# A change to a kernel

A Trainium2 kernel in raw Bass for eight cores. Each change is traced through the code before it is run; then its result is given, and at the end why.

## The inputs

From the reference program:

~~~python
kernel_name = 'mk_recurrent_d2_jaxref_1024_9b3c95'
~~~

The reference program's inputs, by name, type and shape, before any split over the cores:

~~~text
L0_attn_x: float32 [8, 4096, 1024]
L0_attn_Wk: float32 [1024, 1024]
L0_attn_Wv: float32 [1024, 1024]
L0_attn_Wr: float32 [1024, 1024]
L0_attn_Wo: float32 [1024, 1024]
L0_attn_time_decay: float32 [1024]
L0_attn_time_first: float32 [1024]
L0_ffn_w_gate: int32 [3072, 1024]
L0_ffn_w_up: int32 [3072, 1024]
L0_ffn_w_down: int32 [1024, 3072]
L1_attn_guidance_trajectories: float32 [512, 1024]
L1_ffn_weight: float32 [1024, 1024]
~~~

## The kernel

This version passes the check below. Parts that the changes do not touch are left out, as marked.

~~~python
import contextlib
import numpy as np
import ml_dtypes
import concourse.bass as bass
import concourse.mybir as mybir
from concourse.bass_utils import run_bass_kernel_spmd
F32 = mybir.dt.float32
BF16 = mybir.dt.bfloat16
I32 = mybir.dt.int32
AF = mybir.ActivationFunctionType
ALU = mybir.AluOpType
AX = mybir.AxisListType.X
S, D, HID, G = 4096, 1024, 3072, 512
T = 512
NT = T // 128
NCH = S // T
DB = D // 128
HB = HID // 128
GB = G // 128
NU = 28
NR = 4
XO = 8
KVR_BANKS = (6, 7, 0, 1, 2, 3)
def _r(t, pat, **kw):
    return t.rearrange(pat, **kw)
def window_weights():
    W = 8
    def pw(s, k):
        if s - W + k < 0 or s < 1:
            return 0.0
        w = min(s, W)
        j = k - (W - w)
        return 0.1 + 0.9 * j / (w - 1) if w > 1 else 0.1
# ... lines 34 to 44 left out
def build_fused():
    nc = bass.Bass("TRN2", target_bir_lowering=False)
    def dram(name, shape, dt, kind="ExternalInput"):
        return nc.dram_tensor(name, shape, dt, kind=kind).ap()
# ... lines 49 to 54 left out
    tf_c = dram("tf_c", [128, DB], F32)
    guid_d = dram("guid", [G, D], F32)
    wlT_d = dram("wlT", [D, D], F32)
    ident_d = dram("ident", [128, 128], BF16)
    mcat_d = dram("mcat", [128, 256], F32)
    mfirst_d = dram("mfirst", [128, 128], F32)
    ones_d = dram("ones", [128, 128], F32)
    out_d = dram("out", [S, D], F32, "ExternalOutput")
    b_kvr = dram("b_kvr", [8, 128, 3072], BF16, "Internal")
    b_gu = dram("b_gu", [12, 128, 4096], BF16, "Internal")
    b_o = dram("b_o", [2, 128, 4096], BF16, "Internal")
    b_d = dram("b_d", [6, 128, 4096], BF16, "Internal")
    es = contextlib.ExitStack()
    sbt = lambda name, shape, dt: es.enter_context(nc.sbuf_tensor(name, shape, dt))
    ring = [sbt("ring%d" % i, [128, 4096], BF16) for i in range(NR)]
    xbuf = [sbt("xa", [128, NT, D], F32), sbt("xb", [128, NT, D], F32)]
    xn0T = sbt("xn0T", [128, DB, T], BF16)
    kc = [sbt("kc%d" % i, [128, T], BF16) for i in range(2)]
    kvs = sbt("kvs", [128, 8, T], BF16)
    trs = sbt("trs", [128, DB, T], BF16)
    zs = [sbt("zs%d" % i, [128, T], F32) for i in range(2)]
    wkv = [sbt("wkv%d" % i, [128, T], BF16) for i in range(2)]
    h_sb = sbt("h", [128, HB, T], BF16)
    sgt = [sbt("sgt%d" % i, [128, T], BF16) for i in range(2)]
    g0 = [sbt("g0_%d" % i, [128, T], BF16) for i in range(2)]
    t1 = [sbt("t1_%d" % i, [128, T], BF16) for i in range(2)]
    xnt = [sbt("xnt%d" % i, [128, D], BF16) for i in range(2)]
    xn1T = sbt("xn1T", [128, DB, XO + T], BF16)
    eT = sbt("eT", [128, DB, T], BF16)
    dif = sbt("dif", [128, 5, D], BF16)
# ... lines 85 to 104 left out
    mv1 = sbt("mv1", [128, NT, 2], F32)
    rstd0 = sbt("rstd0", [128, NT], F32)
    rstd1 = sbt("rstd1", [128, NT], F32)
# ... lines 108 to 118 left out
    rsum = sbt("rsum", [128, 3], F32)
    gn2 = sbt("gn2", [128, GB], F32)
    ginv = sbt("ginv", [128, GB], F32)
    aw = sbt("aw", [128, DB], F32)
    awsum = sbt("awsum", [128, 1], F32)
    scaleB = sbt("scaleB", [128, 1], F32)
    rscB = sbt("rscB", [128, 1], F32)
    stmp = sbt("stmp", [128, 1], F32)
    ps = es.enter_context(nc.psum_tensor("ps", [128, 8, 512], F32))
    pt = [es_bank for es_bank in (ps[:, 4, :].bitcast(BF16), ps[:, 5, :].bitcast(BF16))]
    names = ["ident", "consts", "wl_in0", "wl_in1", "gu_in", "xin00", "xin01", "xin02", "xin03", "xin10", "xin11", "xin12", "xin13",
             "cl0", "cl1", "cl2", "cl3", "ld0", "ld1", "ld2", "ld3", "wb0", "wb1", "wb2", "wb3", "st0", "st1",
             "x0_tp", "x1_tp", "e_tp", "k_mm", "v_mm", "r_mm", "gate_mm", "up_mm", "o_mm", "du_mm", "dn_mm",
             "den_mm", "dots_mm", "gw_mm", "num_mm", "f1_mm", "g_tp", "tot_mm",
             "apre", "k_ev", "th_ev", "x0_ev", "x1_ev", "m2_a", "w_a", "sg_a", "exp_a", "g1_a", "s_ev", "g0_a",
             "gsq_a", "abs_a", "gt_ev",
             "dpre", "bs0_d", "bn0_d", "ap0_d", "t1_d", "x1_d", "bs1_d", "bn1_d", "ap1_d", "col_d", "kv_d",
             "e_d", "dif_ev", "den_d", "mc_d", "rs_d", "mg_d", "gw_ev", "tg_d", "h_d", "scan_d", "wkv_d", "out_d",
             "gnrm_d", "asum_d", "scl_d", "wp_d", "wl_d",
             "ld_o", "ld_d3", "ld_d5", "ppre", "pstep", "r0_p", "r1_p", "mag_p", "st_p", "x2_p", "ginv_p", "x2_d"]
    q = {n: es.enter_context(nc.semaphore(n)) for n in names}
    xin = [[q["xin%d%d" % (b, j)] for j in range(NT)] for b in range(2)]
    cl = [q["cl%d" % i] for i in range(NR)]
    ld = [q["ld%d" % i] for i in range(NR)]
    wb = [q["wb%d" % i] for i in range(NR)]
    st = [q["st0"], q["st1"]]
    def unit_bf(u):
        if u < 8:
            return b_kvr[u], 3072
        if u < 20:
            return b_gu[u - 8], 4096
        if u in (20, 24):
            return b_o[(u - 20) // 4], 4096
        return b_d[u - 21 if u < 24 else u - 22], 4096
    def unit_in(u):
        if u < 8:
            return w_kvr[u]
        if u < 20:
            return w_gu[u - 8]
        if u in (20, 24):
            return w_o[(u - 20) // 4]
        return w_d[u - 21 if u < 24 else u - 22]
    BF_FROM = (2, 3, 4, 5)
    def wait_landed(e, c, u):
        s = u % NR
        if c < BF_FROM[s]:
            e.wait_ge(cl[s], 16 * (7 * c + u // NR + 1))
        else:
            e.wait_ge(ld[s], 16 * (7 * (c - BF_FROM[s]) + u // NR + 1))
    def wait_written_back(e, c, u):
        s = u % NR
        if c == BF_FROM[s] - 1 and u >= NR:
            e.wait_ge(wb[s], 16 * (u // NR))
        elif c == BF_FROM[s] and u < NR:
            e.wait_ge(wb[s], 16 * 7)
    def wait_consumed(e, n):
        c, u = n // NU, n % NU
        if u < 8:
            e.wait_ge(q["r_mm"], 8 * c + u + 1)
        elif u < 20:
            e.wait_ge(q["up_mm"], 24 * c + 2 * (u - 8) + 2)
        elif u == 20 or u == 24:
            e.wait_ge(q["o_mm"], 8 * c + u - 16)
        elif u == 23 or u == 27:
            e.wait_ge(q["dn_mm"], 8 * c + u - 19)
        else:
            e.wait_ge(q["du_mm"], 4 * c + (u - 20 if u < 24 else u - 22))
    LC = NCH - 1
    DOT_BANKS = (0, 1, 2, 3)
    NUM_BANKS = (4, 0, 4, 6)
    last_g1 = [_r(trs[:, 2 * i:2 * i + 2, :], "p a t -> p (a t)") for i in range(NT)]
    last_gwT = [gwT[:], h_sb[:, 0, :].rearrange("p (g t) -> p g t", g=GB)]
    onesb = _r(gwT[:], "p g t -> p (g t)").bitcast(F32)[:, 0:128]
    xn0_flat = _r(xn0T[:], "p b t -> p (b t)").bitcast(F32)
    last_tg = [tg[0][:], tg[1][:], xn0_flat[:, 0:D], xn0_flat[:, D:2 * D]]
    def xtile(c, j):
        return xbuf[c % 2][:, j, :]
    idle_x = _r(xbuf[(LC + 1) % 2][:], "p j d -> p (j d)").bitcast(BF16)
    last_home = {20: ring[0][:], 21: ring[1][:], 22: ring[2][:], 23: ring[3][:],
                 24: idle_x[:, 0:4096], 25: idle_x[:, 4096:8192], 26: ring[0][:], 27: _r(xn0T[:], "p b t -> p (b t)")}
    last_sem = {24: q["ld_o"], 25: q["ld_d3"], 27: q["ld_d5"]}
    def wait_last_landed(e, u):
        if u in last_sem:
            e.wait_ge(last_sem[u], 16)
        else:
            e.wait_ge(ld[0 if u == 26 else u % NR], 16 * (7 * (LC - BF_FROM[u % NR if u < 24 else 0]) + (7 if u == 26 else 6)))
# ... lines 205 to 210 left out
    def sp(e):
        def load_x(c, j):
            r0 = c * T + j * 128
            e.dma_start(out=xtile(c, j), in_=x_in[r0:r0 + 128, :]).then_inc(xin[c % 2][j], 16)
        def store(t):
            e.wait_ge(q["x2_p"], t + 1)
            e.dma_start(out=out_d[t * 128:(t + 1) * 128, :], in_=tg[t % 2][:]).then_inc(st[t % 2], 16)
        def write_back(c, u):
            if 0 <= c and c == BF_FROM[u % NR] - 1:
                dst, cols = unit_bf(u)
                wait_landed(e, c, u)
                e.dma_start(out=dst, in_=ring[u % NR][:, 0:cols]).then_inc(wb[u % NR], 16)
# ... lines 223 to 239 left out
        def load_last(u):
            src, _ = unit_bf(u)
            sem = last_sem[u] if u in last_sem else ld[0 if u == 26 else u % NR]
            e.dma_start(out=last_home[u], in_=src).then_inc(sem, 16)
# ... lines 244 to 269 left out
        load_last(27)
        e.wait_ge(q["o_mm"], 8 * LC + 4)
        load_last(26)
        for i in range(NT):
            t = 4 * (NCH - 1) + i
            e.wait_ge(q["x2_d"], i + 1)
            e.dma_start(out=out_d[t * 128:(t + 1) * 128, :], in_=last_tg[i]).then_inc(st[t % 2], 16)
        for b in range(2):
            e.wait_ge(st[b], 16 * 16)
    def pool(e):
        steps = [0]
        def fence(ins):
            ins.then_inc(q["pstep"], 1)
            steps[0] += 1
            e.wait_ge(q["pstep"], steps[0])
        def rsqrt(dst, v, n, done):
            y, a = py_[:, 0:n], pa_[:, 0:n]
            fence(e.tensor_tensor(y, v, mhalf[:, 0:n], ALU.pow))
            fence(e.tensor_tensor(a, y, y, ALU.mult))
            fence(e.tensor_tensor(a, a, v, ALU.mult))
            fence(e.tensor_scalar(a, a, -0.5, 1.5, ALU.mult, ALU.add))
            ins = e.tensor_tensor(dst, y, a, ALU.mult)
            if done is None:
                fence(ins)
            else:
                ins.then_inc(q[done], 1)
        def cast(c, u):
            s = u % NR
            if c >= min(NCH, BF_FROM[s]):
                return
            _, cols = unit_bf(u)
            wait_consumed(e, c * NU + u - NR)
            wait_written_back(e, c, u)
            e.dma_start(out=ring[s][:, 0:cols], in_=unit_in(u)).then_inc(cl[s], 16)
        def first_cast(u):
            e.dma_start(out=ring[u][:, 0:3072], in_=unit_in(u)).then_inc(cl[u], 16)
        def ln0_rstd(c, p):
            e.wait_ge(q["bn0_d"], 4 * c + 2 * p + 2)
            fence(e.tensor_scalar(pv_[:, 0:2], mv0[:, 2 * p:2 * p + 2, 1], 1e-5, None, ALU.add))
            rsqrt(rstd0[:, 2 * p:2 * p + 2], pv_[:, 0:2], 2, "r0_p")
        def ln1_rstd(c, p):
            e.wait_ge(q["bn1_d"], 4 * c + 2 * p + 2)
            fence(e.tensor_scalar(pv_[:, 0:2], mv1[:, 2 * p:2 * p + 2, 1], 1e-5, None, ALU.add))
            rsqrt(rstd1[:, 2 * p:2 * p + 2], pv_[:, 0:2], 2, "r1_p")
        def last_rstd(j):
            e.wait_ge(q["bn1_d"], 4 * LC + j + 1)
            fence(e.tensor_scalar(pv_[:, 0:1], mv1[:, j:j + 1, 1], 1e-5, None, ALU.add))
            rsqrt(rstd1[:, j:j + 1], pv_[:, 0:1], 1, "r1_p")
# ... lines 318 to 334 left out
        def window_stats(c):
            if c > 0:
                e.wait_ge(q["den_mm"], c)
                e.wait_ge(q["mg_d"], 4 * c)
                e.tensor_copy(w5[:, 0:1], w5[:, NT:NT + 1])
            e.wait_ge(q["m2_a"], 4 * (c + 1))
# ... lines 341 to 350 left out
        def last_add(c, i):
            t = 4 * c + i
            e.wait_ge(q["tg_d"], t + 1)
            e.tensor_tensor(tg[t % 2][:], tg[t % 2][:], xtile(c, i), ALU.add).then_inc(q["x2_p"], 1)
        def guidance_norms():
            e.wait_ge(q["gsq_a"], 4)
            fence(e.tensor_scalar(pv_[:], gn2[:], 1e-16, None, ALU.max))
            rsqrt(ginv[:], pv_[:], GB, "ginv_p")
# ... lines 359 to 388 left out
    def pe(e):
        def flip(bank, src, done):
            for b in range(DB):
                m = e.transpose(pt[bank][:, b * 128:(b + 1) * 128], src(b), identb[:])
            m.then_inc(q[done], 1)
        def x0_flip(c, j):
            e.wait_ge(q["ap0_d"], 4 * c + j + 1)
            if j >= 2:
                e.wait_ge(q["x0_ev"], 4 * c + j - 1)
            elif c == 1:
                e.wait_ge(q["scl_d"], 3)
                e.wait_ge(q["gt_ev"], 4)
            elif c > 1:
                e.wait_ge(q["gw_ev"], 4 * (c - 2) + j + 3)
            flip(j % 2, lambda b: xnt[j % 2][:, b * 128:(b + 1) * 128], "x0_tp")
        def x1_flip(c, j):
            e.wait_ge(q["ap1_d"], 4 * c + j + 1)
            if j >= 2:
                e.wait_ge(q["x1_ev"], 4 * c + j - 1)
            else:
                e.wait_ge(q["x0_ev"], 4 * (c + 1) + j + 3)
            flip(j % 2, lambda b: xnt[j % 2][:, b * 128:(b + 1) * 128], "x1_tp")
        def e_flip(c, j):
            e.wait_ge(q["e_d"], 4 * c + j + 1)
            if j >= 2:
                e.wait_ge(q["dif_ev"], 4 * c + j - 1)
            else:
                e.wait_ge(q["x1_ev"], 4 * c + j + 3)
            flip(j % 2, lambda b: eT[:, b, j * 128:(j + 1) * 128], "e_tp")
        def last_x1_flip(j):
            e.wait_ge(q["ap1_d"], 4 * LC + j + 1)
            if j > 0:
                e.wait_ge(q["x1_ev"], 4 * LC + j)
            else:
                e.wait_ge(q["gw_ev"], 4 * LC - 1)
            flip(0, lambda b: xnt[j % 2][:, b * 128:(b + 1) * 128], "x1_tp")
        def last_e_flip(j):
            e.wait_ge(q["e_d"], 4 * LC + j + 1)
            if j > 0:
                e.wait_ge(q["dif_ev"], 4 * LC + j)
            else:
                e.wait_ge(q["gw_ev"], 4 * LC)
            flip(1, lambda b: eT[:, b, j * 128:(j + 1) * 128], "e_tp")
        def last_den(p):
            e.wait_ge(q["w_a"], LC + 1 + p)
            if p == 0:
                e.wait_ge(q["g0_a"], 8 * LC + 6)
            else:
                e.wait_ge(q["gw_ev"], 4 * LC + 1)
            o = ps[:, 1 - p, 0:2]
            e.matmul(o, mcat[:, 0:128], w5[:, 1 + 2 * p:3 + 2 * p], start=True, stop=False)
            e.matmul(o, mcat[:, 128:256], w5[:, 2 * p:2 * p + 2], start=False, stop=True).then_inc(q["den_mm"], 1)
        def den(c):
            e.wait_ge(q["w_a"], c + 1)
            e.wait_ge(q["dif_ev"], 4 * c + 4)
            o = ps[:, 5, 0:NT]
            if c == 0:
                e.matmul(o[:, 0:1], mfirst[:], w5[:, 1:2], start=True, stop=True)
                e.matmul(o[:, 1:NT], mcat[:, 0:128], w5[:, 2:NT + 1], start=True, stop=False)
                m = e.matmul(o[:, 1:NT], mcat[:, 128:256], w5[:, 1:NT], start=False, stop=True)
            else:
                e.matmul(o, mcat[:, 0:128], w5[:, 1:NT + 1], start=True, stop=False)
                m = e.matmul(o, mcat[:, 128:256], w5[:, 0:NT], start=False, stop=True)
            m.then_inc(q["den_mm"], 1)
        def dots(c, i, bank):
            if c == LC and i == 0:
                e.wait_ge(q["e_d"], 4 * c + 1)
                e.wait_ge(q["g0_a"], 8 * c + 5)
            elif c == LC and i == 1:
                e.wait_ge(q["e_d"], 4 * c + 2)
                e.wait_ge(q["den_d"], 2 * c + 1)
            elif c == LC:
                e.wait_ge(q["e_d"], 4 * c + i + 1)
                e.wait_ge(q["g0_a"], 8 * c + 5 + i)
            elif i == 0:
                e.wait_ge(q["dif_ev"], 4 * c + 4)
            elif i == 1:
                e.wait_ge(q["den_d"], 2 * c + 1)
            else:
                e.wait_ge(q["gw_ev"], 4 * c + i - 1)
            for b in range(DB):
                m = e.matmul(ps[:, bank, :], eT[:, b, i * 128:(i + 1) * 128], guid_nT[:, b, :],
                             start=(b == 0), stop=(b == DB - 1))
            m.then_inc(q["dots_mm"], 1)
        def f1(c, i, bank):
            t = 4 * c + i
            if c == LC:
                if i > 0:
# ... lines 477 to 479 left out
            elif i > 0:
                e.wait_ge(q["tg_d"], t)
            else:
                e.wait_ge(q["k_ev"], 8 * (c + 1) + 7)
                e.wait_ge(q["kv_d"], 8 * (c + 1) + 7)
            if c == 0 and i == 0:
                e.wait_ge(q["wl_d"], 8)
            e.wait_ge(q["x1_ev"], t + 1)
            for b in range(DB):
                for h2 in range(2):
# ... lines 490 to 492 left out
        def gws(c, i, bank):
            t = 4 * c + i
            e.wait_ge(q["mg_d"], t + 1)
            for gi in range(GB):
                o = ps[:, bank, gi * 128:(gi + 1) * 128]
                m = e.matmul(o, exps[t % 3][:, gi * 128:(gi + 1) * 128], mg[t % 3][:, 0:128],
                             start=True, stop=(t == 0))
                if t > 0:
                    m = e.matmul(o, exps[(t - 1) % 3][:, gi * 128:(gi + 1) * 128],
                                 mg[(t - 1) % 3][:, 128:256], start=False, stop=True)
            m.then_inc(q["gw_mm"], 1)
        def num(c, i, bank):
# ... lines 505 to 507 left out
            elif i == 0:
                e.wait_ge(q["dif_ev"], 4 * c + 4)
                e.wait_ge(q["x1_ev"], 4 * c + 4)
            elif i == 1:
                e.wait_ge(q["den_d"], 2 * c + 3)
                e.wait_ge(q["gw_ev"], 4 * c + 2)
            elif i == 2:
                e.wait_ge(q["tg_d"], 4 * c + 1)
            else:
                e.wait_ge(q["g1_a"], 4 * c + 4)
            w = last_gwT[i % 2] if c == LC else gwT[:]
            e.wait_ge(q["mc_d"], t + 1)
            for h2 in range(2):
                e.matmul(ps[:, bank + h2, :], mc[t % 3][:, 0:128], dif[:, t % 5, h2 * 512:(h2 + 1) * 512],
                         start=True, stop=False)
            if t > 0:
                for h2 in range(2):
                    e.matmul(ps[0:32, bank + h2, :], mc[(t - 1) % 3][:, 128:160],
                             dif[:, (t - 1) % 5, h2 * 512:(h2 + 1) * 512], start=False, stop=False)
            e.wait_ge(q["gw_ev"], t + 1)
            for gi in range(GB):
                for h2 in range(2):
                    m = e.matmul(ps[:, bank + h2, :], w[:, gi, :], guidb[:, gi, h2 * 512:(h2 + 1) * 512],
                                 start=False, stop=(gi == GB - 1))
            m.then_inc(q["num_mm"], 1)
        def kvr(c):
            e.wait_ge(q["x0_ev"], 4 * c + 4)
            for eb in range(DB):
# ... lines 536 to 541 left out
                    elif c > 0 and n < 2:
                        e.wait_ge(q["s_ev"], 8 * c - 1 + n)
                    elif c > 0:
                        e.wait_ge(q["g0_a"], 8 * (c - 1) + 4 + n - 1)
                    for i in range(DB):
                        m = e.matmul(ps[:, KVR_BANKS[n % 6], :], wv[:, k, i, :], xn0T[:, i, :],
                                     start=(i == 0), stop=(i == DB - 1))
                    m.then_inc(q[done], 1)
                if c > 0:
                    if 1 <= eb < 3:
                        x1_flip(c - 1, 2 * eb - 2)
                        x1_flip(c - 1, 2 * eb - 1)
                    elif 3 <= eb < 5:
                        e_flip(c - 1, 2 * eb - 6)
                        e_flip(c - 1, 2 * eb - 5)
        def ug(c):
            for hb in range(HB):
                u = 8 + hb // 2
                if hb % 2 == 0:
                    wait_landed(e, c, u)
                wv = ring[u % NR][:].rearrange("p (b k i e) -> p b k i e", b=2, k=2, i=DB)
                for k, done, evicted in ((0, "gate_mm", "sg_a"), (1, "up_mm", "h_d")):
                    if hb >= 2:
                        e.wait_ge(q[evicted], 24 * c + hb - 1)
                    elif hb == 0 and k == 0:
                        e.wait_ge(q["th_ev"], 8 * c + 7)
                    elif hb == 0:
                        e.wait_ge(q["k_ev"], 8 * c + 8)
                    elif k == 0:
                        e.wait_ge(q["kv_d"], 8 * c + 8)
                    else:
                        e.wait_ge(q["th_ev"], 8 * c + 8)
                    for i in range(DB):
                        m = e.matmul(ps[:, (2 * hb + k) % 4, :], wv[:, hb % 2, k, i, :], xn0T[:, i, :],
                                     start=(i == 0), stop=(i == DB - 1))
                    m.then_inc(q[done], 1)
                if c > 0:
                    i, at = hb // 6, hb % 6
                    if hb == 0:
                        den(c - 1)
                    if at == 0:
                        dots(c - 1, i, 4 + i % 2)
                    elif at == 1:
                        f1(c - 1, i, 6)
                    elif at == 3:
                        gws(c - 1, i, 4 + i % 2)
                    elif at == 4:
                        num(c - 1, i, 6)
                else:
                    if 7 <= hb < 11:
                        gi = hb - 7
                        e.wait_ge(q["gnrm_d"], gi + 1)
                        if gi >= 2:
                            e.wait_ge(q["gt_ev"], gi - 1)
                        else:
                            e.wait_ge(q["x0_ev"], gi + 3)
                        flip(gi % 2, lambda b: xnt[gi % 2][:, b * 128:(b + 1) * 128], "g_tp")
                    elif hb == 22:
                        e.wait_ge(q["gt_ev"], 4)
                        e.wait_ge(q["consts"], 80)
                        e.wait_ge(q["asum_d"], 1)
                        e.matmul(ps[:, 4, 0:1], onesb, awsum[:], start=True, stop=True).then_inc(q["tot_mm"], 1)
        def od(c):
            for h2 in range(2):
                u = 20 + 4 * h2
                wait_landed(e, c, u)
                if h2 == 0:
                    e.wait_ge(q["out_d"], 8 * c + 8)
                wv = ring[u % NR][:].rearrange("p (i e) -> p i e", i=DB)
                for j in range(NT):
# ... lines 612 to 614 left out
                    elif c > 0:
                        e.wait_ge(q["tg_d"], 4 * c)
                    else:
                        e.wait_ge(q["kv_d"], 7)
                        e.wait_ge(q["k_ev"], 7)
                    for i in range(DB):
                        m = e.matmul(ps[:, 6 + j % 2, :], trs[:, i, j * 128:(j + 1) * 128], wv[:, i, :],
                                     start=(i == 0), stop=(i == DB - 1))
                    m.then_inc(q["o_mm"], 1)
                if h2 == 0:
                    e.wait_ge(q["h_d"], 24 * c + 24)
                elif c + 1 < NCH:
                    x0_flip(c + 1, 3)
                for v in range(3):
# ... lines 629 to 631 left out
                    for j in range(NT):
# ... lines 633 to 637 left out
                        if v == 2:
                            m.then_inc(q["dn_mm"], 1)
                        elif j == NT - 1:
                            m.then_inc(q["du_mm"], 1)
                    if h2 == 0 and c + 1 < NCH:
                        x0_flip(c + 1, v)
        def last_od():
            c = LC
            for h2 in range(2):
# ... lines 647 to 650 left out
                for j in range(NT):
                    if h2 == 1 or j >= 2:
                        e.wait_ge(q["s_ev"], 8 * c + 4 * h2 + j - 1)
                    else:
                        e.wait_ge(q["tg_d"], 4 * c)
                    for i in range(DB):
                        m = e.matmul(ps[:, 6 + j % 2, :], trs[:, i, j * 128:(j + 1) * 128], wv[:, i, :],
                                     start=(i == 0), stop=(i == DB - 1))
                    m.then_inc(q["o_mm"], 1)
            e.wait_ge(q["h_d"], 24 * c + 24)
            def down(j, h2, v):
                u = 21 + 4 * h2 + v
                if j == 0:
                    wait_last_landed(e, u)
                elif j >= 2 and v == 0:
                    e.wait_ge(q["g0_a"], 8 * c + 2 * (j - 2) + h2 + 1)
                wv = last_home[u].rearrange("p (b e) -> p b e", b=8)
                for b in range(8):
                    m = e.matmul(ps[:, 2 * (j % 2) + h2, :], h_sb[:, 8 * v + b, j * 128:(j + 1) * 128], wv[:, b, :],
                                 start=(v == 0 and b == 0), stop=(v == 2 and b == 7))
                if v == 2:
                    m.then_inc(q["dn_mm"], 1)
            for j in range(2):
                for h2 in range(2):
# ... lines 675 to 722 left out
    def dve(e):
        def ln0_stats(c, j):
            e.wait_ge(xin[c % 2][j], 16 * (c // 2 + 1))
            e.bn_stats(bst0[:, j, 0:6], xtile(c, j)[:, 0:512])
            e.bn_stats(bst0[:, j, 6:12], xtile(c, j)[:, 512:1024]).then_inc(q["bs0_d"], 1)
            e.wait_ge(q["bs0_d"], 4 * c + j + 1)
            e.bn_aggr(mv0[:, j, :], bst0[:, j, :]).then_inc(q["bn0_d"], 1)
        def ln0_apply(c, j):
            if j >= 2:
                e.wait_ge(q["x0_tp"], 4 * c + j - 1)
            elif c == 1:
                e.wait_ge(q["g_tp"], 4)
            elif c > 1:
                e.wait_ge(q["x1_tp"], 4 * (c - 2) + j + 3)
            e.wait_ge(q["r0_p"], 2 * c + j // 2 + 1)
            e.tensor_scalar(xnt[j % 2][:], xtile(c, j), mv0[:, j, 0:1], rstd0[:, j:j + 1],
                            ALU.subtract, ALU.mult).then_inc(q["ap0_d"], 1)
        def residual(c, h2, j):
            n = 8 * c + 4 * h2 + j
            half = slice(h2 * 512, (h2 + 1) * 512)
            e.wait_ge(q["g0_a"], n + 1)
            e.wait_ge(q["s_ev"], n + 1)
            e.tensor_tensor(t1[j % 2][:], kvs[:, 4 * h2 + j, :], g0[j % 2][:], ALU.mult).then_inc(q["t1_d"], 1)
            e.wait_ge(q["t1_d"], n + 1)
            e.tensor_tensor(xtile(c, j)[:, half], xtile(c, j)[:, half], t1[j % 2][:], ALU.add
                            ).then_inc(q["x1_d"], 1)
            e.wait_ge(q["x1_d"], n + 1)
            e.bn_stats(bst1[:, j, 6 * h2:6 * h2 + 6], xtile(c, j)[:, half]).then_inc(q["bs1_d"], 1)
            if h2 == 1:
                e.wait_ge(q["bs1_d"], n + 1)
                e.bn_aggr(mv1[:, j, :], bst1[:, j, :]).then_inc(q["bn1_d"], 1)
        def last_residual(j, h2):
            c = LC
            n = 8 * c + 2 * j + h2
            half = slice(h2 * 512, (h2 + 1) * 512)
            e.wait_ge(q["g0_a"], n + 1)
            e.wait_ge(q["s_ev"], 8 * c + 4 * h2 + j + 1)
            e.tensor_tensor(t1[h2][:], kvs[:, 4 * h2 + j, :], g0[h2][:], ALU.mult).then_inc(q["t1_d"], 1)
            e.wait_ge(q["t1_d"], n + 1)
            e.tensor_tensor(xtile(c, j)[:, half], xtile(c, j)[:, half], t1[h2][:], ALU.add).then_inc(q["x1_d"], 1)
            e.wait_ge(q["x1_d"], n + 1)
            e.bn_stats(bst1[:, j, 6 * h2:6 * h2 + 6], xtile(c, j)[:, half]).then_inc(q["bs1_d"], 1)
            if h2 == 1:
                e.wait_ge(q["bs1_d"], n + 1)
                e.bn_aggr(mv1[:, j, :], bst1[:, j, :]).then_inc(q["bn1_d"], 1)
        def ln1_apply(c, j):
            if j >= 2:
                e.wait_ge(q["x1_tp"], 4 * c + j - 1)
            elif c < LC:
                e.wait_ge(q["x0_tp"], 4 * (c + 1) + j + 3)
            if c < LC:
                e.wait_ge(q["r1_p"], 2 * c + j // 2 + 1)
            else:
                e.wait_ge(q["r1_p"], 2 * c + j + 1)
            e.tensor_scalar(xnt[j % 2][:], xtile(c, j), mv1[:, j, 0:1], rstd1[:, j:j + 1],
                            ALU.subtract, ALU.mult).then_inc(q["ap1_d"], 1)
        def diffs(c, j):
            e.wait_ge(q["x1_ev"], 4 * c + j + 1)
            a = XO + j * 128
            e.tensor_tensor(eT[:, :, j * 128:(j + 1) * 128], xn1T[:, :, a:a + 128], xn1T[:, :, a - 1:a + 127],
                            ALU.subtract).then_inc(q["e_d"], 1)
        def dif_evict(c, j):
            t = 4 * c + j
            e.wait_ge(q["e_tp"], t + 1)
            e.tensor_copy(dif[:, t % 5, :], pt[j % 2] if c < LC else pt[1]).then_inc(q["dif_ev"], 1)
        def kv(c, eb):
            e.wait_ge(q["k_ev"], 8 * c + eb + 1)
            e.wait_ge(q["v_mm"], 8 * c + eb + 1)
            e.tensor_tensor(kvs[:, eb, :], ps[:, KVR_BANKS[(3 * eb + 1) % 6], :], kc[eb % 2][:], ALU.mult
                            ).then_inc(q["kv_d"], 1)
        def recur(c, eb):
            n = 8 * c + eb
            z = zs[eb % 2]
            e.wait_ge(q["kv_d"], n + 1)
            e.tensor_tensor_scan(z[:], dec[:, eb:eb + 1].broadcast_to([128, T]), kvs[:, eb, :],
                                 zcarry[:, eb:eb + 1], ALU.mult, ALU.add).then_inc(q["scan_d"], 1)
            e.wait_ge(q["scan_d"], n + 1)
            e.scalar_tensor_tensor(wkv[eb % 2][:, 0:1], kvs[:, eb, 0:1], eu[:, eb:eb + 1], zcarry[:, eb:eb + 1],
                                   ALU.mult, ALU.add)
            e.scalar_tensor_tensor(wkv[eb % 2][:, 1:T], kvs[:, eb, 1:T], eu[:, eb:eb + 1], z[:, 0:T - 1],
                                   ALU.mult, ALU.add).then_inc(q["wkv_d"], 1)
            e.wait_ge(q["wkv_d"], n + 1)
            e.tensor_copy(zcarry[:, eb:eb + 1], z[:, T - 1:T])
            e.wait_ge(q["th_ev"], n + 1)
            e.scalar_tensor_tensor(trs[:, eb, :], trs[:, eb, :], 1.0, wkv[eb % 2][:], ALU.add, ALU.mult
                                   ).then_inc(q["out_d"], 1)
        def window_matrix(c, i):
            t = 4 * c + i
            e.wait_ge(q["st_p"], c + 1 if c < LC else c + 1 + i // 2)
            if t >= 3:
                e.wait_ge(q["num_mm"], t - 1)
            if t == 0:
                e.tensor_scalar(mc[0][:, 128:160], mcat[:, 128:160], c1s[:, 0:1], None, ALU.mult)
                e.tensor_scalar(mc[0][:, 0:128], mfirst[:], c1s[:, 0:1], None, ALU.mult).then_inc(q["mc_d"], 1)
            else:
                e.tensor_scalar(mc[t % 3][:], mcat[:, 0:160], c1s[:, i:i + 1], None, ALU.mult).then_inc(q["mc_d"], 1)
        def softmax_matrix(c, i):
            t = 4 * c + i
            e.wait_ge(q["exp_a"], t + 1)
            e.reciprocal(rsum[:, t % 3:t % 3 + 1], sume[:, t % 3:t % 3 + 1]).then_inc(q["rs_d"], 1)
            e.wait_ge(q["rs_d"], t + 1)
            if t >= 3:
                e.wait_ge(q["gw_mm"], t - 1)
            r, c2 = rsum[:, t % 3:t % 3 + 1], c2s[:, i:i + 1]
            if t == 0:
                e.tensor_scalar(mg[0][:, 128:256], mcat[:, 128:256], r, c2, ALU.mult, ALU.mult)
                e.tensor_scalar(mg[0][:, 0:128], mfirst[:], r, c2, ALU.mult, ALU.mult).then_inc(q["mg_d"], 1)
            else:
                e.tensor_scalar(mg[t % 3][:], mcat[:], r, c2, ALU.mult, ALU.mult).then_inc(q["mg_d"], 1)
        def gw_evict(c, i, bank):
            t = 4 * c + i
            e.wait_ge(q["gw_mm"], t + 1)
            if c == LC and i > 0:
                e.wait_ge(q["num_mm"], t - 1)
            elif t > 0:
                e.wait_ge(q["num_mm"], t)
            w = last_gwT[i % 2] if c == LC else gwT[:]
            if c == LC and i == 1:
                e.wait_ge(q["dn_mm"], 8 * NCH)
            e.tensor_copy(w, ps[:, bank, :].rearrange("p (g t) -> p g t", g=GB)).then_inc(q["gw_ev"], 1)
        def last_window_sum(p):
            e.wait_ge(q["den_mm"], LC + 1 + p)
            o = rden[:, 2 * p:2 * p + 2]
            e.tensor_scalar_max(o, ps[:, 1 - p, 0:2], 1e-8).then_inc(q["den_d"], 1)
            e.wait_ge(q["den_d"], 2 * LC + 2 * p + 1)
            e.reciprocal(o, o).then_inc(q["den_d"], 1)
        def window_sum(c):
            e.wait_ge(q["den_mm"], c + 1)
            e.tensor_scalar_max(rden[:], ps[:, 5, 0:NT], 1e-8).then_inc(q["den_d"], 1)
            e.wait_ge(q["den_d"], 2 * c + 1)
            e.reciprocal(rden[:], rden[:]).then_inc(q["den_d"], 1)
        def trajectory(c, i):
            t = 4 * c + i
            e.wait_ge(q["num_mm"], t + 1)
            e.wait_ge(q["g1_a"], t + 1)
            e.wait_ge(q["den_d"], 2 * c + 2)
            if t >= 2:
                e.wait_ge(st[t % 2], 16 * (t // 2))
            e.scalar_tensor_tensor(tg[t % 2][:], _r(ps[:, 6:8, :], "p a b -> p (a b)"), rden[:, i:i + 1], g1[:],
                                   ALU.mult, ALU.mult).then_inc(q["tg_d"], 1)
        def last_trajectory(c, i):
            t = 4 * c + i
            e.wait_ge(q["num_mm"], t + 1)
            e.wait_ge(q["g1_a"], t + 1)
            e.wait_ge(q["den_d"], 2 * c + 2 + 2 * (i // 2))
            if i < 2:
                e.wait_ge(st[t % 2], 16 * (t // 2))
            o = ps[:, NUM_BANKS[i]:NUM_BANKS[i] + 2, :]
            e.scalar_tensor_tensor(last_tg[i], _r(o, "p a b -> p (a b)"), rden[:, i:i + 1], last_g1[i],
                                   ALU.mult, ALU.mult).then_inc(q["tg_d"], 1)
            e.wait_ge(q["tg_d"], t + 1)
            e.tensor_tensor(last_tg[i], last_tg[i], xtile(c, i), ALU.add).then_inc(q["x2_d"], 1)
        def kvr(c):
            if c > 0:
                L = c - 1
                if L > 0:
                    e.tensor_copy(xn1T[:, :, XO - 1:XO], xn1T[:, :, XO + T - 1:XO + T]).then_inc(q["col_d"], 1)
                for j in range(3):
                    residual(L, 1, j)
                ln1_apply(L, 0)
                residual(L, 1, 3)
                ln1_apply(L, 1)
            if c == 0:
                for eb in range(DB):
                    kv(c, eb)
                return
            kv(c, 0)
            ln1_apply(L, 2)
            ln1_apply(L, 3)
            kv(c, 1)
            diffs(L, 0)
            diffs(L, 1)
            kv(c, 2)
            diffs(L, 2)
            diffs(L, 3)
            kv(c, 3)
            dif_evict(L, 0)
            dif_evict(L, 1)
            kv(c, 4)
            dif_evict(L, 2)
            dif_evict(L, 3)
            for eb in range(5, DB):
                kv(c, eb)
        def ug(c):
            L = c - 1
            for hb in range(HB):
                n = 24 * c + hb
                e.wait_ge(q["sg_a"], n + 1)
                e.wait_ge(q["up_mm"], n + 1)
                e.tensor_tensor(h_sb[:, hb, :], ps[:, (2 * hb + 1) % 4, :], sgt[hb % 2][:], ALU.mult
                                ).then_inc(q["h_d"], 1)
                if hb % 2 == 0 and hb < 16:
                    recur(c, hb // 2)
                if c > 0:
                    i, at = hb // 6, hb % 6
                    if hb == 0:
                        window_sum(L)
                    if at == 0:
                        window_matrix(L, i)
                    elif at == 1:
                        softmax_matrix(L, i)
                    elif at == 3:
                        gw_evict(L, i, 4 + i % 2)
                    elif at == 4:
                        trajectory(L, i)
                else:
                    prep(hb)
        def prep(hb):
            if 5 <= hb < 9:
# ... lines 932 to 938 left out
                else:
                    e.wait_ge(q["x0_tp"], gi + 3)
                e.tensor_scalar(xnt[gi % 2][:], guid_st[gi], ginv[:, gi:gi + 1], None, ALU.mult
                                ).then_inc(q["gnrm_d"], 1)
# ... lines 943 to 953 left out
        def ternary(i):
            e.tensor_scalar(wl_tern[:, i, :], wl_st[i], rscB[:, 0:1], 0.5, ALU.mult, ALU.is_gt)
            e.tensor_scalar(h_flag[i % 2], wl_st[i], rscB[:, 0:1], -0.5, ALU.mult, ALU.is_lt).then_inc(q["wp_d"], 1)
            e.wait_ge(q["wp_d"], i + 1)
            e.tensor_tensor(wl_tern[:, i, :], wl_tern[:, i, :], h_flag[i % 2], ALU.subtract).then_inc(q["wl_d"], 1)
        h_flag = [zs[i][:].bitcast(BF16) for i in range(2)]
        def od(c):
# ... lines 961 to 1042 left out
        last_od()
    def act(e):
        def x0_evict(c, j):
            e.wait_ge(q["x0_tp"], 4 * c + j + 1)
            e.copy(xn0T[:, :, j * 128:(j + 1) * 128], _r(pt[j % 2], "p (i t) -> p i t", i=DB)
                   ).then_inc(q["x0_ev"], 1)
        def x1_evict(c, j):
            e.wait_ge(q["x1_tp"], 4 * c + j + 1)
            if j == 3 and c > 0:
                e.wait_ge(q["col_d"], c)
            a = XO + j * 128
            e.copy(xn1T[:, :, a:a + 128], _r(pt[j % 2] if c < LC else pt[0], "p (i t) -> p i t", i=DB)).then_inc(q["x1_ev"], 1)
        def square(c, j):
            t = 4 * c + j
            e.wait_ge(q["dif_ev"], t + 1)
            if j == 0 and c > 0:
                e.wait_ge(q["st_p"], c)
                e.wait_ge(q["tg_d"], 4 * c)
            if t > 0:
                e.wait_ge(q["m2_a"], t)
            e.activation(g1[:], dif[:, t % 5, :], AF.Square, accum_out=m2[:, j:j + 1]).then_inc(q["m2_a"], 1)
        def weights(c):
            e.wait_ge(q["mag_p"], c + 1)
            e.activation(w5[:, 1:NT + 1], mag[:], AF.Tanh, scale=2.0).then_inc(q["w_a"], 1)
        def last_weights(p):
            e.wait_ge(q["mag_p"], LC + 1 + p)
            e.activation(w5[:, 1 + 2 * p:3 + 2 * p], mag[:, 2 * p:2 * p + 2], AF.Tanh, scale=2.0).then_inc(q["w_a"], 1)
        def softmax_exp(c, i, bank):
            t = 4 * c + i
            e.wait_ge(q["dots_mm"], t + 1)
            e.wait_ge(q["st_p"], c + 1 if c < LC else c + 1 + i // 2)
            if t >= 3:
                e.wait_ge(q["gw_mm"], t - 1)
                e.wait_ge(q["rs_d"], t - 2)
            e.activation(exps[t % 3][:], ps[:, bank, :], AF.Exp, scale=esc[:, i:i + 1],
                         accum_out=sume[:, t % 3:t % 3 + 1]).then_inc(q["exp_a"], 1)
        def gate1(c, i, bank):
            t = 4 * c + i
            e.wait_ge(q["f1_mm"], t + 1)
            if i > 0:
                e.wait_ge(q["tg_d"], t)
            else:
                e.wait_ge(q["m2_a"], 4 * c + 4)
            e.activation(g1[:], _r(ps[:, bank:bank + 2, :], "p a b -> p (a b)"), AF.Silu, scale=scaleB[:, 0:1]
                         ).then_inc(q["g1_a"], 1)
        def last_gate1(c, i, bank):
            t = 4 * c + i
            e.wait_ge(q["f1_mm"], t + 1)
            e.activation(last_g1[i], _r(ps[:, bank:bank + 2, :], "p a b -> p (a b)"), AF.Silu, scale=scaleB[:, 0:1]
                         ).then_inc(q["g1_a"], 1)
        def down_gate(c, h2, j):
            n = 8 * c + 4 * h2 + j
            e.wait_ge(q["dn_mm"], n + 1)
            if n >= 2:
                e.wait_ge(q["t1_d"], n - 1)
            e.activation(g0[j % 2][:], ps[:, j, :], AF.Silu, scale=1.0 / 16129.0).then_inc(q["g0_a"], 1)
        def last_down_gate(j, h2):
            n = 8 * LC + 2 * j + h2
            e.wait_ge(q["dn_mm"], n + 1)
            e.wait_ge(q["t1_d"], n - 1)
            e.activation(g0[h2][:], ps[:, 2 * (j % 2) + h2, :], AF.Silu, scale=1.0 / 16129.0).then_inc(q["g0_a"], 1)
        def attn_evict(c, h2, j):
            n = 8 * c + 4 * h2 + j
            e.wait_ge(q["o_mm"], n + 1)
            e.activation(kvs[:, 4 * h2 + j, :], ps[:, 6 + j % 2, :], AF.Copy, scale=0.5).then_inc(q["s_ev"], 1)
        def kvr(c):
            L = c - 1
            for eb in range(DB):
                n = 8 * c + eb
                e.wait_ge(q["k_mm"], n + 1)
                if n >= 2:
                    e.wait_ge(q["kv_d"], n - 1)
                e.copy(kc[eb % 2][:], ps[:, KVR_BANKS[3 * eb % 6], :]).then_inc(q["k_ev"], 1)
                e.wait_ge(q["r_mm"], n + 1)
                if eb == 0 and c > 0:
                    e.wait_ge(q["o_mm"], 8 * c)
                e.activation(trs[:, eb, :], ps[:, KVR_BANKS[(3 * eb + 2) % 6], :], AF.Tanh, scale=0.5
                             ).then_inc(q["th_ev"], 1)
                if c > 0:
                    if 1 <= eb < 3:
                        x1_evict(L, 2 * eb - 2)
                        x1_evict(L, 2 * eb - 1)
                    elif 4 <= eb < 6:
                        square(L, 2 * eb - 8)
                        square(L, 2 * eb - 7)
                    elif eb == 7:
                        weights(L)
        def ug(c):
            L = c - 1
            for hb in range(HB):
                n = 24 * c + hb
                if c > 0:
                    if hb % 6 == 1:
                        softmax_exp(L, hb // 6, 4 + hb // 6 % 2)
                    elif hb % 6 == 2:
                        gate1(L, hb // 6, 6)
                else:
                    prep(hb)
                e.wait_ge(q["gate_mm"], n + 1)
                if n >= 2:
                    e.wait_ge(q["h_d"], n - 1)
                e.activation(sgt[hb % 2][:], ps[:, 2 * hb % 4, :], AF.Silu, scale=1.0 / 127.0
                             ).then_inc(q["sg_a"], 1)
# ... lines 1146 to 1238 left out
    def blocks(w, dt):
        w = np.asarray(w, dt)
        o, i = w.shape
        return w.reshape(o // 128, 128, i // 128, 128).transpose(0, 3, 2, 1)
    def halves(w, dt):
        w = np.asarray(w, dt)
        o, i = w.shape
        return w.reshape(2, o // 2, i // 128, 128).transpose(0, 3, 2, 1)
# ... lines 1247 to 1263 left out
_NC_CACHE = {}
def kernel(**inputs):
    x = np.asarray(inputs["L0_attn_x"], np.float32)
    B = x.shape[0]
# ... lines 1268 to 1279 left out
~~~

## The check

Each version is built for the chip and then run in the instruction-level simulator with its race detector on. The run must end, and the outputs must be finite and agree with the reference within bounds. A version can fail by a data race, a semaphore race, a deadlock, NaN or inf, wrong values, a read of memory that it has not written, or a refusal by the build. The simulator fills memory that was never written with NaN and refuses most reads of bytes that still belong to an earlier tile.

## Change 1, to the kernel above

~~~diff
--- before.py
+++ after.py
@@ -64,6 +64,7 @@
     b_gu = dram("b_gu", [12, 128, 4096], BF16, "Internal")
     b_o = dram("b_o", [2, 128, 4096], BF16, "Internal")
     b_d = dram("b_d", [6, 128, 4096], BF16, "Internal")
+    row_d = dram("row", [1, D], BF16, "Internal")
     es = contextlib.ExitStack()
     sbt = lambda name, shape, dt: es.enter_context(nc.sbuf_tensor(name, shape, dt))
     ring = [sbt("ring%d" % i, [128, 4096], BF16) for i in range(NR)]
@@ -128,12 +129,12 @@
     pt = [es_bank for es_bank in (ps[:, 4, :].bitcast(BF16), ps[:, 5, :].bitcast(BF16))]
     names = ["ident", "consts", "wl_in0", "wl_in1", "gu_in", "xin00", "xin01", "xin02", "xin03", "xin10", "xin11", "xin12", "xin13",
              "cl0", "cl1", "cl2", "cl3", "ld0", "ld1", "ld2", "ld3", "wb0", "wb1", "wb2", "wb3", "st0", "st1",
-             "x0_tp", "x1_tp", "e_tp", "k_mm", "v_mm", "r_mm", "gate_mm", "up_mm", "o_mm", "du_mm", "dn_mm",
+             "x0_tp", "x1_tp", "e_tp", "sh0", "sh1", "sh2", "sh3", "cr0", "cr1", "cr2", "cr3", "row", "k_mm", "v_mm", "r_mm", "gate_mm", "up_mm", "o_mm", "du_mm", "dn_mm",
              "den_mm", "dots_mm", "gw_mm", "num_mm", "f1_mm", "g_tp", "tot_mm",
              "apre", "k_ev", "th_ev", "x0_ev", "x1_ev", "m2_a", "w_a", "sg_a", "exp_a", "g1_a", "s_ev", "g0_a",
              "gsq_a", "abs_a", "gt_ev",
              "dpre", "bs0_d", "bn0_d", "ap0_d", "t1_d", "x1_d", "bs1_d", "bn1_d", "ap1_d", "col_d", "kv_d",
-             "e_d", "dif_ev", "den_d", "mc_d", "rs_d", "mg_d", "gw_ev", "tg_d", "h_d", "scan_d", "wkv_d", "out_d",
+             "row0_d", "e_d", "dif_ev", "den_d", "mc_d", "rs_d", "mg_d", "gw_ev", "tg_d", "h_d", "scan_d", "wkv_d", "out_d",
              "gnrm_d", "asum_d", "scl_d", "wp_d", "wl_d",
              "ld_o", "ld_d3", "ld_d5", "ppre", "pstep", "r0_p", "r1_p", "mag_p", "st_p", "x2_p", "ginv_p", "x2_d"]
     q = {n: es.enter_context(nc.semaphore(n)) for n in names}
@@ -142,6 +143,8 @@
     ld = [q["ld%d" % i] for i in range(NR)]
     wb = [q["wb%d" % i] for i in range(NR)]
     st = [q["st0"], q["st1"]]
+    sh = [q["sh%d" % j] for j in range(NT)]
+    cr = [q["cr%d" % j] for j in range(NT)]
     def unit_bf(u):
         if u < 8:
             return b_kvr[u], 3072
@@ -186,6 +189,7 @@
     LC = NCH - 1
     DOT_BANKS = (0, 1, 2, 3)
     NUM_BANKS = (4, 0, 4, 6)
+    xnt1 = [_r(h_sb[:, 2 * j:2 * j + 2, :], "p a t -> p (a t)") for j in range(NT)]
     last_g1 = [_r(trs[:, 2 * i:2 * i + 2, :], "p a t -> p (a t)") for i in range(NT)]
     last_gwT = [gwT[:], h_sb[:, 0, :].rearrange("p (g t) -> p g t", g=GB)]
     onesb = _r(gwT[:], "p g t -> p (g t)").bitcast(F32)[:, 0:128]
@@ -407,14 +411,7 @@
                 e.wait_ge(q["x1_ev"], 4 * c + j - 1)
             else:
                 e.wait_ge(q["x0_ev"], 4 * (c + 1) + j + 3)
-            flip(j % 2, lambda b: xnt[j % 2][:, b * 128:(b + 1) * 128], "x1_tp")
-        def e_flip(c, j):
-            e.wait_ge(q["e_d"], 4 * c + j + 1)
-            if j >= 2:
-                e.wait_ge(q["dif_ev"], 4 * c + j - 1)
-            else:
-                e.wait_ge(q["x1_ev"], 4 * c + j + 3)
-            flip(j % 2, lambda b: eT[:, b, j * 128:(j + 1) * 128], "e_tp")
+            flip(j % 2, lambda b: xnt1[j][:, b * 128:(b + 1) * 128], "x1_tp")
         def last_x1_flip(j):
             e.wait_ge(q["ap1_d"], 4 * LC + j + 1)
             if j > 0:
@@ -440,7 +437,7 @@
             e.matmul(o, mcat[:, 128:256], w5[:, 2 * p:2 * p + 2], start=False, stop=True).then_inc(q["den_mm"], 1)
         def den(c):
             e.wait_ge(q["w_a"], c + 1)
-            e.wait_ge(q["dif_ev"], 4 * c + 4)
+            e.wait_ge(q["x1_ev"], 4 * c + 4)
             o = ps[:, 5, 0:NT]
             if c == 0:
                 e.matmul(o[:, 0:1], mfirst[:], w5[:, 1:2], start=True, stop=True)
@@ -461,7 +458,7 @@
                 e.wait_ge(q["e_d"], 4 * c + i + 1)
                 e.wait_ge(q["g0_a"], 8 * c + 5 + i)
             elif i == 0:
-                e.wait_ge(q["dif_ev"], 4 * c + 4)
+                e.wait_ge(q["e_d"], 4 * c + 4)
             elif i == 1:
                 e.wait_ge(q["den_d"], 2 * c + 1)
             else:
@@ -551,9 +548,6 @@
                     if 1 <= eb < 3:
                         x1_flip(c - 1, 2 * eb - 2)
                         x1_flip(c - 1, 2 * eb - 1)
-                    elif 3 <= eb < 5:
-                        e_flip(c - 1, 2 * eb - 6)
-                        e_flip(c - 1, 2 * eb - 5)
         def ug(c):
             for hb in range(HB):
                 u = 8 + hb // 2
@@ -733,7 +727,7 @@
             elif c == 1:
                 e.wait_ge(q["g_tp"], 4)
             elif c > 1:
-                e.wait_ge(q["x1_tp"], 4 * (c - 2) + j + 3)
+                e.wait_ge(q["x0_tp"], 4 * (c - 1) + j + 3)
             e.wait_ge(q["r0_p"], 2 * c + j // 2 + 1)
             e.tensor_scalar(xnt[j % 2][:], xtile(c, j), mv0[:, j, 0:1], rstd0[:, j:j + 1],
                             ALU.subtract, ALU.mult).then_inc(q["ap0_d"], 1)
@@ -766,15 +760,18 @@
                 e.wait_ge(q["bs1_d"], n + 1)
                 e.bn_aggr(mv1[:, j, :], bst1[:, j, :]).then_inc(q["bn1_d"], 1)
         def ln1_apply(c, j):
-            if j >= 2:
-                e.wait_ge(q["x1_tp"], 4 * c + j - 1)
-            elif c < LC:
-                e.wait_ge(q["x0_tp"], 4 * (c + 1) + j + 3)
             if c < LC:
+                o = xnt1[j]
+                e.wait_ge(q["dn_mm"], 8 * c + 5)
                 e.wait_ge(q["r1_p"], 2 * c + j // 2 + 1)
             else:
+                o = xnt[j % 2][:]
+                if j >= 2:
+                    e.wait_ge(q["x1_tp"], 4 * c + j - 1)
+                else:
+                    e.wait_ge(q["x0_tp"], 4 * c + j + 3)
                 e.wait_ge(q["r1_p"], 2 * c + j + 1)
-            e.tensor_scalar(xnt[j % 2][:], xtile(c, j), mv1[:, j, 0:1], rstd1[:, j:j + 1],
+            e.tensor_scalar(o, xtile(c, j), mv1[:, j, 0:1], rstd1[:, j:j + 1],
                             ALU.subtract, ALU.mult).then_inc(q["ap1_d"], 1)
         def diffs(c, j):
             e.wait_ge(q["x1_ev"], 4 * c + j + 1)
@@ -783,8 +780,18 @@
                             ALU.subtract).then_inc(q["e_d"], 1)
         def dif_evict(c, j):
             t = 4 * c + j
-            e.wait_ge(q["e_tp"], t + 1)
+            e.wait_ge(q["e_tp"], j + 1)
             e.tensor_copy(dif[:, t % 5, :], pt[j % 2] if c < LC else pt[1]).then_inc(q["dif_ev"], 1)
+        def token_diffs(c, j):
+            t = 4 * c + j
+            e.wait_ge(sh[j], 32 * (c + 1))
+            if j > 0:
+                e.wait_ge(cr[j - 1], 16 * (c + 1))
+            elif c > 0:
+                e.wait_ge(q["row"], 16 * c)
+            else:
+                e.wait_ge(q["row0_d"], 1)
+            e.tensor_tensor(dif[:, t % 5, :], xnt1[j], dif[:, t % 5, :], ALU.subtract).then_inc(q["dif_ev"], 1)
         def kv(c, eb):
             e.wait_ge(q["k_ev"], 8 * c + eb + 1)
             e.wait_ge(q["v_mm"], 8 * c + eb + 1)
@@ -877,6 +884,8 @@
                 L = c - 1
                 if L > 0:
                     e.tensor_copy(xn1T[:, :, XO - 1:XO], xn1T[:, :, XO + T - 1:XO + T]).then_inc(q["col_d"], 1)
+                else:
+                    e.memset(dif[0:1, 0, :], 0.0).then_inc(q["row0_d"], 1)
                 for j in range(3):
                     residual(L, 1, j)
                 ln1_apply(L, 0)
@@ -890,17 +899,17 @@
             ln1_apply(L, 2)
             ln1_apply(L, 3)
             kv(c, 1)
+            kv(c, 2)
             diffs(L, 0)
             diffs(L, 1)
-            kv(c, 2)
+            kv(c, 3)
             diffs(L, 2)
             diffs(L, 3)
-            kv(c, 3)
-            dif_evict(L, 0)
-            dif_evict(L, 1)
             kv(c, 4)
-            dif_evict(L, 2)
-            dif_evict(L, 3)
+            token_diffs(L, 0)
+            token_diffs(L, 1)
+            token_diffs(L, 2)
+            token_diffs(L, 3)
             for eb in range(5, DB):
                 kv(c, eb)
         def ug(c):
@@ -909,6 +918,8 @@
                 n = 24 * c + hb
                 e.wait_ge(q["sg_a"], n + 1)
                 e.wait_ge(q["up_mm"], n + 1)
+                if hb == 0 and 0 < c < LC:
+                    e.wait_ge(cr[3], 16 * c)
                 e.tensor_tensor(h_sb[:, hb, :], ps[:, (2 * hb + 1) % 4, :], sgt[hb % 2][:], ALU.mult
                                 ).then_inc(q["h_d"], 1)
                 if hb % 2 == 0 and hb < 16:
@@ -1052,6 +1063,24 @@
                 e.wait_ge(q["col_d"], c)
             a = XO + j * 128
             e.copy(xn1T[:, :, a:a + 128], _r(pt[j % 2] if c < LC else pt[0], "p (i t) -> p i t", i=DB)).then_inc(q["x1_ev"], 1)
+        def shift(c, j):
+            t = 4 * c + j
+            if t >= 5:
+                e.wait_ge(q["num_mm"], t - 3)
+            if j == 0 and c > 0:
+                e.wait_ge(cr[3], 16 * c)
+                e.dma_start(out=dif[0:1, t % 5, :], in_=row_d).then_inc(q["row"], 16)
+            e.wait_ge(q["ap1_d"], t + 1)
+            e.dma_start(out=dif[1:113, t % 5, :], in_=xnt1[j][0:112, :]).then_inc(sh[j], 16)
+            e.dma_start(out=dif[113:128, t % 5, :], in_=xnt1[j][112:127, :]).then_inc(sh[j], 16)
+            if j < 3:
+                if t >= 4:
+                    e.wait_ge(q["num_mm"], t - 2)
+                e.dma_start(out=dif[0:1, (t + 1) % 5, :], in_=xnt1[j][127:128, :]).then_inc(cr[j], 16)
+            elif c + 1 < LC:
+                if c > 0:
+                    e.wait_ge(q["row"], 16 * c)
+                e.dma_start(out=row_d, in_=xnt1[j][127:128, :]).then_inc(cr[j], 16)
         def square(c, j):
             t = 4 * c + j
             e.wait_ge(q["dif_ev"], t + 1)
@@ -1119,12 +1148,15 @@
                 e.activation(trs[:, eb, :], ps[:, KVR_BANKS[(3 * eb + 2) % 6], :], AF.Tanh, scale=0.5
                              ).then_inc(q["th_ev"], 1)
                 if c > 0:
+                    if eb < 2:
+                        shift(L, 2 * eb)
+                        shift(L, 2 * eb + 1)
                     if 1 <= eb < 3:
                         x1_evict(L, 2 * eb - 2)
                         x1_evict(L, 2 * eb - 1)
-                    elif 4 <= eb < 6:
-                        square(L, 2 * eb - 8)
-                        square(L, 2 * eb - 7)
+                    elif 5 <= eb < 7:
+                        square(L, 2 * eb - 10)
+                        square(L, 2 * eb - 9)
                     elif eb == 7:
                         weights(L)
         def ug(c):
~~~

### Trace

1. The hunks in order:
 - `row_d`: new DRAM tensor [1, 1024] BF16.
 - New semaphores `sh0..3`, `cr0..3`, `row`, `row0_d`.
 - `xnt1[j]`: views of `h_sb` blocks 2j and 2j+1.
 - `x1_flip` reads `xnt1[j]`; `e_flip` and its calls are removed.
 - `den` waits on `x1_ev`; `dots` with i=0 waits on `e_d`.
 - `ln0_apply` for c>1 waits on `x0_tp`. `ln1_apply` for c<LC writes `xnt1` behind `dn_mm`; for LC it keeps `xnt`.
 - `dif_evict` waits `e_tp` j+1. New `token_diffs` subtracts in place in `dif`.
 - DVE `kvr`: memset of `dif[0:1, 0, :]`, reordered calls. `ug` waits `cr[3]` at hb 0.
 - ACT `shift` issues DMAs at eb 0 and 1; `square` moves to eb 5 and 6.

2. Shapes. `h_sb[:, 2*j:2*j+2, :]` is 2 × 512 = 1024 bf16 columns, which equals D. The four views use blocks 0 to 7 of 24. `dif[1:113]` receives 112 rows, `dif[113:128]` receives 15, and row 0 receives the carry, so all 128 partitions are filled. Both inputs and the output of `token_diffs` start at partition 0, which keeps to the Trainium skill's Vector engine rule about starting quadrants. The DMAs step partitions in dim 0 only. No SBUF is added.

3. Does `ln1_apply` overwrite `h_sb` while down-projection still reads it? Blocks 0 to 7 belong to v=0 (`h_sb[:, 8 * v + b, ...]`). In `od(c)`, `dn_mm` counts four for h2=0 and then one per j at v=2 of h2=1. The value 8c+5 is thus the first v=2 group of h2=1, after every v=0 matmul. The Trainium skill's TensorE page says matmuls start and complete in program order, so the v=0 reads are over.

4. Who still reads `xnt1` when `ug(c)` writes `h_sb[:, 0, :]`? PE flips come before the matmuls of `up_mm` 24c+1, on which DVE waits. The shifted-row DMAs are covered by `sh[j]` 32(L+1) in `token_diffs`. Carries j=0..2 are covered by `cr[j - 1]`. The row-127 store of j=3 is covered by `e.wait_ge(cr[3], 16 * c)`. At c=7, L=6 and `c + 1 < LC` is 7<7, so no such store exists and the excluded wait is not needed. DVE's own reads raise `dif_ev`, which ACT's `square` waits for before ACT raises the `sg_a` that DVE waits on.

5. Counts. `cr[3]` receives six increments of 16, for chunks 0 to 5, reaching 96. The largest waits are 16·6 in `shift(6, 0)` and 16·6 in `ug(6)`, both reachable. `row` is incremented for chunks 1 to 6, reaching 96; `token_diffs(6, 0)` asks for 96. `sh[j]` gains 32 per chunk over seven chunks, and the wait at L=6 is 224. Two DMAs share `sh[j]`, but the wait is the sum of both, so a partial mixture cannot satisfy it. The next chunk's increments need `ap1_d`, which DVE raises only after the older wait.

6. Could a later `row` increment satisfy an earlier wait? `shift(c+1, 0)` has t=4c+4 and waits `num_mm` 4c+1; `num(c, 0)` needs `dif_ev` 4c+4, after `token_diffs(c, 0)`. For t=4 the guard is skipped, but chunk 0 waits on `row0_d` instead. This is ordered.

7. Slot reuse in `dif`. Slot t%5 last held t-5, read by `num(t-5)` and, as the previous tile, `num(t-4)`. `num_mm` t-3 means `num(t-4)` has finished. At L=3, j=3, t=15, the wait is 12, all of chunk 2. The carry into (t+1)%5 needs `num(t-3)` finished, and its wait is t-2; at j=2, t=14, this is 12 as well. The j=0 row load at t=4 goes to slot 4, which is unused so far. The `square` read of an old occupant precedes its `num` through `m2_a`, the window statistics and `st_p`; part of `window_stats` is left out, but its `m2_a` wait is printed.

8. First writes. `token_diffs(0, 0)` reads row 0 of slot 0 after `row0_d`, and rows 1 to 127 after `sh0` reaches 32. Slots 1 to 3 get row 0 from `cr0..2`. For chunk 1 slot 4 gets row 0 from `row_d`, stored by `shift(0, 3)` and gated by `cr[3]` 16. The rewrite of `row_d` waits until `row` reaches 16c, so the load has ended.

9. Is the subtraction the same? Before, `diffs` subtracted bf16 neighbours into bf16 `eT` and a transpose copied it. Now the same bf16 values are subtracted in token order. The initial column `XO - 1` is set in left-out lines; the zero in `row0_d` is the natural predecessor of token 0, though that older value cannot be read here.

10. `xnt` after the split. `ln0_apply(c, j)` with j<2 follows the reader `x0_flip(c-1, j+2)`, which raises `x0_tp` to 4(c-1)+j+3, exactly the wait. At c=1 `g_tp` 4 guards the guidance flips. For LC, `ln1_apply` waits `x0_tp` 4c+j+3, the flip of j+2. `last_x1_flip` still reads `xnt`, consistent with that branch.

11. PSUM banks 4 and 5 after removing `e_flip`. The last user is `x1_evict`, so `den` on bank 5 after `x1_ev` 4c+4 is safe. `dots` i=0 on bank 4 waits `e_d` 4c+4, and `diffs(c, 3)` itself waited `x1_ev` 4c+4. Banks 4 and 5 get `dots` i=1 after `den_d`. The lost `e_tp` increments matter only to `dif_evict`, which now counts from 1 with `last_e_flip`. `num` with i=0 still waits `dif_ev` in the last chunk, and in the others `mc_d`, which DVE raises after `token_diffs`, so its operands are complete.

12. Does `kvr(c)` deadlock? ACT at eb 0 stops in `shift(L, 1)` for `ap1_d` 4L+2; DVE gives it before `kv(c, 0)`, needing only residuals and Pool rstd. At eb 1, `shift(L, 3)` needs `ap1_d` 4L+4, behind `kv(c, 0)`, whose `k_ev` ACT raised at eb 0. PE needs `x1_ev` for flips 2 and 3, raised at ACT eb 1. DVE's `diffs` 0 and 1 come after `kv(c, 2)`; ACT's eb 2 copy needs only `kv_d` 8c+1. `diffs` 2 and 3 come after `kv(c, 3)`, by which ACT has evicted all four. `square` at eb 5 needs `dif_ev`, issued before `kv(c, 5)`, while ACT's eb 5 copy needs only `kv_d` 8c+4. Some PE bank waits are left out, but no printed edge points backward.

13. WAR on `eT`: `diffs(L, j)` waits for `x1_ev`, behind flips that follow every `dots` of the earlier chunk on PE. This stays closed without `e_flip`.

14. No fault is established. The riskiest access is the reuse of `h_sb` as `xnt1` under DMA reads; it is closed by `token_diffs`' `sh`/`cr` waits and by `e.wait_ge(cr[3], 16 * c)`. The forecast is that this version passes, with residual doubt in the left-out staging and bank waits.

Verdict before the run: it passes the check (chance of passing: 86 in 100).

### Result

The version passed the check. It also gave the right result on a Trainium2 chip.

## Why change 1 passed

A near version failed with a semaphore race:

~~~text
SemaphoreRace: DVE (I-11797) waits for semaphore $130 sh0 >= 32, which can be met by Activation (I-14602) (incremented it to 16), Activation (I-14603) (incremented it to 32) and also by Activation (I-14615) (incremented it to 48), Activation (I-14616) (incremented it to 64): on hardware the wait may pass after either.
~~~

From that version to this one (the hunks that bear on the fault; one other is left out):

~~~diff
--- before.py
+++ after.py
@@ -130,5 +130,5 @@
     names = ["ident", "consts", "wl_in0", "wl_in1", "gu_in", "xin00", "xin01", "xin02", "xin03", "xin10", "xin11", "xin12", "xin13",
              "cl0", "cl1", "cl2", "cl3", "ld0", "ld1", "ld2", "ld3", "wb0", "wb1", "wb2", "wb3", "st0", "st1",
-             "x0_tp", "x1_tp", "e_tp", "sh0", "sh1", "cr0", "cr1", "row", "k_mm", "v_mm", "r_mm", "gate_mm", "up_mm", "o_mm", "du_mm", "dn_mm",
+             "x0_tp", "x1_tp", "e_tp", "sh0", "sh1", "sh2", "sh3", "cr0", "cr1", "cr2", "cr3", "row", "k_mm", "v_mm", "r_mm", "gate_mm", "up_mm", "o_mm", "du_mm", "dn_mm",
              "den_mm", "dots_mm", "gw_mm", "num_mm", "f1_mm", "g_tp", "tot_mm",
              "apre", "k_ev", "th_ev", "x0_ev", "x1_ev", "m2_a", "w_a", "sg_a", "exp_a", "g1_a", "s_ev", "g0_a",
@@ -144,6 +144,6 @@
     wb = [q["wb%d" % i] for i in range(NR)]
     st = [q["st0"], q["st1"]]
-    sh = [q["sh0"], q["sh1"]]
-    cr = [q["cr0"], q["cr1"]]
+    sh = [q["sh%d" % j] for j in range(NT)]
+    cr = [q["cr%d" % j] for j in range(NT)]
     def unit_bf(u):
         if u < 8:
@@ -785,7 +785,7 @@
         def token_diffs(c, j):
             t = 4 * c + j
-            e.wait_ge(sh[j % 2], 32 * (2 * c + j // 2 + 1))
+            e.wait_ge(sh[j], 32 * (c + 1))
             if j > 0:
-                e.wait_ge(cr[(j - 1) % 2], 16 * (2 * c + (j - 1) // 2 + 1))
+                e.wait_ge(cr[j - 1], 16 * (c + 1))
             elif c > 0:
                 e.wait_ge(q["row"], 16 * c)
@@ -1069,17 +1069,17 @@
                 e.wait_ge(q["num_mm"], t - 3)
             if j == 0 and c > 0:
-                e.wait_ge(cr[1], 16 * 2 * c)
+                e.wait_ge(cr[3], 16 * c)
                 e.dma_start(out=dif[0:1, t % 5, :], in_=row_d).then_inc(q["row"], 16)
             e.wait_ge(q["ap1_d"], t + 1)
-            e.dma_start(out=dif[1:113, t % 5, :], in_=xnt1[j][0:112, :]).then_inc(sh[j % 2], 16)
-            e.dma_start(out=dif[113:128, t % 5, :], in_=xnt1[j][112:127, :]).then_inc(sh[j % 2], 16)
+            e.dma_start(out=dif[1:113, t % 5, :], in_=xnt1[j][0:112, :]).then_inc(sh[j], 16)
+            e.dma_start(out=dif[113:128, t % 5, :], in_=xnt1[j][112:127, :]).then_inc(sh[j], 16)
             if j < 3:
                 if t >= 4:
                     e.wait_ge(q["num_mm"], t - 2)
-                e.dma_start(out=dif[0:1, (t + 1) % 5, :], in_=xnt1[j][127:128, :]).then_inc(cr[j % 2], 16)
+                e.dma_start(out=dif[0:1, (t + 1) % 5, :], in_=xnt1[j][127:128, :]).then_inc(cr[j], 16)
             elif c + 1 < LC:
                 if c > 0:
                     e.wait_ge(q["row"], 16 * c)
-                e.dma_start(out=row_d, in_=xnt1[j][127:128, :]).then_inc(cr[j % 2], 16)
+                e.dma_start(out=row_d, in_=xnt1[j][127:128, :]).then_inc(cr[j], 16)
         def square(c, j):
             t = 4 * c + j
~~~

The change could most easily have broken at `token_diffs`, which reads rows written by two DMAs per tile. ACT issues `shift(L, 0)` to `shift(L, 3)` at eb 0 and 1, while DVE reaches `token_diffs` only after `kv(c, 4)`, so all four tiles' DMAs may be in flight together.

The near version used `sh[j % 2]`, so tiles 0 and 2 shared `sh0`. The message names four increments: I-14602 and I-14603 to 16 and 32, and I-14615 and I-14616 to 48 and 64. ACT issues the DMAs on `sh0` in program order, so the first pair is `shift(0, 0)` and the second `shift(0, 2)`. The only wait printed in `shift(0, 2)` before its `sh0` DMAs that applies at t=2 is for `ap1_d` 3, which DVE raises before it reaches `token_diffs`, so nothing ordered the second pair after DVE's wait for 32, nor after the first pair's increments, which that wait counted. The Trainium skill's DMA page gives the deciding rule: increments arrive per SDMA engine, so DMAs sharing a semaphore can fill each other's count, and each in-flight slot needs its own.

Now `sh[j]` gets exactly 32 per chunk and the wait is `32 * (c + 1)`, which needs both DMAs in full. Its next increment comes from `shift(c + 1, j)`, behind `e.wait_ge(q["ap1_d"], t + 1)`. DVE raises that count after its older `token_diffs` wait, in program order. `cr[j]` got the same split.

The trace in hindsight. Step 5 decided it: `sh[j]` gains 32 per chunk, two DMAs share it, and the next increments need an `ap1_d` that DVE raises after the older wait. The counts recheck: `cr[3]` 96, `row` 96, `sh[j]` 224.

Step 11 is false in "Banks 4 and 5 get `dots` i=1 after `den_d`": the call passes `4 + i % 2`, so i=1 uses bank 5 only, and i=0 uses bank 4. Its conclusion holds.

Steps 3, 7, 9 and 12 leaned partly on left-out lines (the down-projection matmul of `od`, whose `h_sb` index step 3 takes from `last_od`; `window_stats`; the initial `XO - 1` column; PE bank waits). The pass settles these for the simulator and the given data; the correct chip result agrees.

To carry over. When several DMAs signal one consumer, check whether a later DMA on the same semaphore, which the earlier wait does not count, is ordered after that wait or after the increments that it counts; if it is ordered after neither, order it so, let the wait ask for the sum of all of them, or give each in-flight slot its own semaphore.
